# A change to a kernel

A Trainium2 kernel in raw Bass. Each change is traced through the code before it is run; then its result is given, and at the end why.

## The inputs

The reference program's inputs, by name, type and shape:

~~~text
L0_attn_x: float32 [4, 1024, 256]
L0_attn_wq: float32 [256, 256]
L0_attn_bq: float32 [256]
L0_attn_wk: float32 [256, 256]
L0_attn_bk: float32 [256]
L0_attn_wv: float32 [256, 256]
L0_attn_bv: float32 [256]
L0_attn_wo: float32 [256, 256]
L0_attn_bo: float32 [256]
L0_ffn_wqkv: float32 [2, 256, 1536]
L0_ffn_q_scale: float32 [2, 64]
L0_ffn_k_scale: float32 [2, 64]
L0_ffn_wo: float32 [2, 512, 256]
L0_ffn_ln_g: float32 [2, 256]
L0_ffn_ln_b: float32 [2, 256]
L0_ffn_w1: float32 [2, 256, 1364]
L0_ffn_b1: float32 [2, 1364]
L0_ffn_w2: float32 [2, 682, 256]
L0_ffn_b2: float32 [2, 256]
~~~

## The kernel

This version passes the check below. Parts that the changes do not touch are left out, as marked.

~~~python
import concourse.bass as bass
import numpy as np
from concourse import mybir
from contextlib import ExitStack
F32 = mybir.dt.float32
F32R = mybir.dt.float32r
BF16 = mybir.dt.bfloat16
ALU = mybir.AluOpType
ACT = mybir.ActivationFunctionType
AX = mybir.AxisListType
P = 128
B, T, D = 4, 1024, 256
KD = D // P
NT = T // P
CH = 512
NC = T // CH
TC = CH // P
H1, HD1 = 16, 16
HG = 4
NG = H1 // HG
GF = HG * HD1
VW = 32
TERMS = ((0, 0), (0, 1), (0, 2), (1, 0), (1, 1), (2, 0))
STK = len(TERMS) * HD1
DEPTH, H2, HD2, WIN = 2, 8, 64, 128
INNER = H2 * HD2
HID = int(D * 4 * 2 / 3)
QK_SCALE = 8.0
HT = -(-HID // P)
# ... lines 30 to 41 left out
    def __init__(self, sem, per, credit=0):
        self.sem, self.per, self.credit = sem, per, credit
    def of(self, iteration, item):
        return iteration * self.per + (item + 1 + self.credit)
def wait_apart(eng, passed, sem, value):
    eng.wait_ge(sem, value)
    eng.sem_inc(passed, 1)
def prepare(nc, x_all, ident, neg_half, passed, a):
    with ExitStack() as ctx:
        sb = lambda name, shape, dt=F32: ctx.enter_context(nc.sbuf_tensor(name, shape, dt))
        ps = lambda name, shape: ctx.enter_context(nc.psum_tensor(name, shape, F32))
        sem = lambda name: ctx.enter_context(nc.semaphore(name))
# ... lines 54 to 86 left out
        NI = NC * 2 * KD
# ... lines 88 to 91 left out
        mid_ready = Count(sem("mid_ready"), NI, 2)
# ... lines 93 to 140 left out
        def _(dve):
# ... lines 142 to 144 left out
            dve.sem_inc(mid_ready.sem, mid_ready.credit)
# ... lines 146 to 152 left out
            def averages(b):
                wait_apart(dve, passed, counted.sem, counted.of(b, NT - 1))
                for t in range(NT):
                    dve.bn_aggr(mean_var[:, t, :], stats[:, t, :]).then_inc(averaged.sem, 1)
            def take_over(b):
# ... lines 158 to 162 left out
                wait_apart(dve, passed, moved.sem, moved.of(b, 1))
            def normalise(b, t):
                dve.wait_ge(turned_ready.sem, turned_ready.of(b, t - 2))
                dve.tensor_scalar(xn[:, t % 2, :], x_all[:, bass.ds(b * NT + t, 1), :], mean[:, t:t + 1],
                                  rstd[:, t:t + 1], ALU.subtract, ALU.mult).then_inc(xn_ready.sem, 1)
# ... lines 168 to 176 left out
            def mid_low(b, i):
                dve.wait_ge(rest_ready.sem, rest_ready.of(b, i))
                dve.tensor_copy(parts[:, i % 4, 1, :], rest[:, i % 4, :]).then_inc(mid_ready.sem, 1)
                dve.wait_ge(mid_ready.sem, mid_ready.of(b, i))
# ... lines 181 to 210 left out
            dve.tensor_scalar(b_qk[:, 0:KD], b_qk[:, 0:KD], HD1 ** -0.5, None, ALU.mult).then_inc(scaled_bias, 1)
# ... lines 212 to 215 left out
        def _(pool):
            pool.sem_inc(rest_ready.sem, rest_ready.credit)
            def deviations(b):
                pool.wait_ge(averaged.sem, averaged.of(b, NT - 1))
                wait_apart(pool, passed, moved.sem, moved.of(b, -1))
# ... lines 221 to 264 left out
        def _(pe):
# ... lines 266 to 268 left out
            def turn(b, t):
                pe.wait_ge(xn_ready.sem, xn_ready.of(b, t))
                pe.wait_ge(xn_t_ready.sem, xn_t_ready.of(b, t - 2))
                for k in range(KD):
                    mm = pe.transpose(turned[t % 2][:, k * P:(k + 1) * P], xn[:, t % 2, k * P:(k + 1) * P], ident[:, :])
# ... lines 274 to 305 left out
NS = len(SETS)
# ... lines 307 to 309 left out
PIECES = [(qt, k0, min(CH, (qt + 1) * P - k0)) for qt in range(NT) for k0 in range(0, (qt + 1) * P, CH)]
NP = len(PIECES)
# ... lines 312 to 332 left out
def causal_attention(nc, x_all, ident, ident_b, causal_b, passed, a):
    with ExitStack() as ctx:
        sb = lambda name, shape, dt=F32: ctx.enter_context(nc.sbuf_tensor(name, shape, dt))
        ps = lambda name: ctx.enter_context(nc.psum_tensor(name, [P, CH], F32))
        sem = lambda name: ctx.enter_context(nc.semaphore(name))
# ... lines 338 to 346 left out
        inv_sum = sb("inv_sum", [P, NC, TC, HG])
# ... lines 348 to 357 left out
        s_ps = [ps(f"s_ps{i}") for i in range(3)]
        o_ps, ot_ps = ps("o_ps"), ps("ot_ps")
        shift_ps = ot_ps
        def count(name, items, credit=0):
            return Count(sem(name), SLOTS * items, credit)
        st_ready = count("st_ready", NS * HG)
        exp_done = count("exp_done", NS * HG, 8)
        masked = count("masked", len(DIAGONAL))
        pv_done = count("pv_done", NS, 3)
        s_ready = count("s_ready", NP * HG)
# ... lines 368 to 373 left out
        o_copied = count("o_copied", NC, 1)
# ... lines 375 to 465 left out
        def _(pe):
# ... lines 467 to 470 left out
            def score_piece(group, i):
                slot, h, (qt, k0, kw) = group[1], i // NP, PIECES[i % NP]
                pe.wait_ge(piece_done.sem, when(piece_done, group, NP * HG, i - 3))
                last = k0 + kw == (qt + 1) * P
                mm = pe.matmul(s_ps[i % 3][:, 0:kw], q_stack[0:STK, slot, h, qt * P:(qt + 1) * P],
                               k_stack[0:STK, slot, h, k0:k0 + kw], start=True, stop=not last)
                if last:
                    mm = pe.matmul(s_ps[i % 3][:, kw - P:kw], ident_b[:, :], causal_b[:, :], start=False, stop=True)
                mm.then_inc(s_ready.sem, 1)
# ... lines 480 to 483 left out
            def shifted_score(group, i):
# ... lines 485 to 489 left out
                pe.wait_ge(exp_done.sem, when(exp_done, group, NS * HG, i - 3))
# ... lines 491 to 493 left out
            def add_values(group, n):
# ... lines 495 to 497 left out
                pe.wait_ge(exp_done.sem, when(exp_done, group, NS * HG, n * HG + HG - 1))
                if n in DIAGONAL:
                    pe.wait_ge(masked.sem, when(masked, group, len(DIAGONAL), DIAGONAL.index(n)))
                if kt == 0:
                    pe.wait_ge(o_copied.sem, when(o_copied, group, NC, c - 1))
                for h in range(HG):
                    mm = pe.matmul(o_ps[h * VW:(h + 1) * VW, q0:CH], v_sb[:, slot, kt, h * VW:(h + 1) * VW],
                                   probs[:, n % 3, h, q0:CH], start=kt == 0, stop=kt == (c + 1) * TC - 1,
                                   tile_position=(0, h * VW))
                mm.then_inc(pv_done.sem, 1)
            def turn_output(group, c):
                pe.wait_ge(o_copied.sem, when(o_copied, group, NC, c))
                for j in range(TC):
                    mm = pe.transpose(ot_ps[:, j * P:(j + 1) * P], o_sb[:, c, j * P:(j + 1) * P], ident[:, :])
# ... lines 512 to 554 left out
        def _(act):
            for c in (exp_done, o_copied):
# ... lines 557 to 560 left out
            def exponential(group, i):
# ... lines 562 to 566 left out
                act.activation(probs[:, n % 3, h, q0:CH], st_ps[i % 3][:, q0:CH], ACT.Exp).then_inc(exp_done.sem, 1)
            def copy_output(group, c):
                act.wait_ge(pv_done.sem, when(pv_done, group, NS, (NS if c else TC) - 1))
                act.copy(o_sb[:, c, :], o_ps[:, :]).then_inc(o_copied.sem, 1)
            def high_parts(l):
# ... lines 572 to 574 left out
                for i in range(4):
                    cols = slice(i * PIECE, (i + 1) * PIECE)
# ... lines 577 to 596 left out
        def _(dve):
            for c in (piece_done, att_ready):
                dve.sem_inc(c.sem, c.credit)
            def reduce_piece(group, i):
                h, (qt, k0, kw) = i // NP, PIECES[i % NP]
                dve.wait_ge(s_ready.sem, when(s_ready, group, NP * HG, i))
                dve.tensor_reduce(piece_negmax[:, h, i % NP:i % NP + 1], s_ps[i % 3][:, 0:kw], AX.X, ALU.max,
# ... lines 604 to 606 left out
            def join(group, half):
                h = slice(half * HALF, (half + 1) * HALF)
# ... lines 609 to 618 left out
            def normalise(group, c):
                ot = ot_ps[:, :].rearrange("p (t h w) -> p t h w", t=TC, h=HG)
                dve.wait_ge(ot_ready.sem, when(ot_ready, group, NC, c))
                dve.reciprocal(inv_sum[:, c], ot[:, :, :, HD1]).then_inc(summed.sem, 1)
                dve.wait_ge(summed.sem, when(summed, group, NC, c))
                dve.wait_ge(att_stored[c], (group[0] * SLOTS + group[1]) * 16 + 16)
                dve.tensor_tensor(att[:, c], ot[:, :, :, 0:HD1],
                                  inv_sum[:, c].unsqueeze(3).to_broadcast([P, TC, HG, HD1]),
                                  ALU.mult).then_inc(att_ready.sem, 1)
# ... lines 628 to 645 left out
        def _(pool):
# ... lines 647 to 654 left out
            def low_parts(l):
                for i in range(4):
                    cols = slice(i * PIECE, (i + 1) * PIECE)
# ... lines 658 to 660 left out
            def group_work(group, previous, following):
                for n in DIAGONAL:
                    q0 = first_query(*SETS[n])
                    wait_apart(pool, passed, exp_done.sem, when(exp_done, group, NS * HG, n * HG + HG - 1))
# ... lines 665 to 674 left out
def project_causal(nc, x_all, ident, neg_half, passed, a):
    with ExitStack() as ctx:
        sb = lambda name, shape, dt=F32: ctx.enter_context(nc.sbuf_tensor(name, shape, dt))
        ps = lambda name: ctx.enter_context(nc.psum_tensor(name, [P, CH], F32))
        sem = lambda name: ctx.enter_context(nc.semaphore(name))
        count = lambda name, credit=0, per=NT: Count(sem(name), per, credit)
# ... lines 681 to 751 left out
        def _(pe):
# ... lines 753 to 755 left out
            def turn_att(b, t):
                pe.wait_ge(att_in[t % 4], b * (16 * NT // 4) + 16 * (t // 4 + 1))
                pe.wait_ge(att_t_ready.sem, att_t_ready.of(b, t - 2))
                for k in range(KD):
                    mm = pe.transpose(at_ps[t % 2][:, k * P:(k + 1) * P], att[:, t % 4, 2 * k:2 * k + 2, :], ident[:, :])
# ... lines 761 to 768 left out
            def turn_x(b, t):
                pe.wait_ge(xn_ready.sem, xn_ready.of(b, t))
                pe.wait_ge(xt_copied.sem, xt_copied.of(b, t - 2))
                for k in range(KD):
                    mm = pe.transpose(xt_ps[t % 2][:, k * P:(k + 1) * P], xn[:, t % 2, k * P:(k + 1) * P], ident[:, :])
# ... lines 774 to 800 left out
        def _(pool):
            def deviation(b, t):
                wait_apart(pool, passed, averaged.sem, averaged.of(b, t))
# ... lines 804 to 814 left out
        def _(dve):
# ... lines 816 to 826 left out
            def average(b, t):
                wait_apart(dve, passed, counted.sem, counted.of(b, t))
                dve.bn_aggr(mean_var[:, t % 4, :], stats[:, t % 2, :]).then_inc(averaged.sem, 1)
            def normalise(b, t):
                dve.wait_ge(rstd_ready.sem, rstd_ready.of(b, t))
                dve.wait_ge(xt_ready.sem, xt_ready.of(b, t - 2))
                dve.tensor_scalar(xn[:, t % 2, :], x1[:, t % 4, :], mean_var[:, t % 4, 0:1], rstd[:, t % 4:t % 4 + 1],
                                  ALU.subtract, ALU.mult).then_inc(xn_ready.sem, 1)
# ... lines 835 to 839 left out
PAIRS = H2 // 2
PW = 2 * WIN
WPC = CH // WIN
UNITS = NT * PAIRS
GROUPS = UNITS // 2
AHEAD = 3
PARTS = ((0, 0), (0, 1), (1, 0))
GS = 4
EARLY = 2
VR = 6
OUT_AT, NORM_AT = 5 * PAIRS + 1, 6 * PAIRS
LAST = DEPTH * B - 1
def place(u, h):
    q = u % PAIRS
    return q // 2 * 2 + h, q % 2
def layers(nc, ident, neg_half, passed, a):
    with ExitStack() as ctx:
        sb = lambda name, shape, dt=F32: ctx.enter_context(nc.sbuf_tensor(name, shape, dt))
        sem = lambda name: ctx.enter_context(nc.semaphore(name))
        count = lambda name, per, credit=0: Count(sem(name), per, credit)
        qkv_ps = ctx.enter_context(nc.psum_tensor("qkv_ps", [P, 3 * CH], F32))
        turn_ps, s0, s1, pt_ps, o_ps = [ctx.enter_context(nc.psum_tensor(n, [P, CH], F32))
                                        for n in ("turn_ps2", "s2_ps0", "s2_ps1", "pt_ps2", "o_ps2")]
        q_ps, v_ps, s_ps = qkv_ps[:, 0:2 * CH], qkv_ps[:, 2 * CH:3 * CH], (s0, s1)
        ln_ps = (qkv_ps[:, 0:CH], qkv_ps[:, CH:2 * CH])
        pair = ((s0, s1), (pt_ps, o_ps))
# ... lines 866 to 870 left out
        w_down = lambda part, j, m: w_ffn[:, part, DOWN0 + j * D + m * P:DOWN0 + j * D + (m + 1) * P]
        b_up = sb("b_up", [P, 2, HT])
        b_down = sb("b_down", [P, KD])
        ln_g = sb("ln_g", [P, KD])
        ln_b = sb("ln_b", [P, KD])
        head_scale = sb("head_scale", [P, 4, HD2])
        turn_by = sb("turn_by", [P, NT, 4, HD2])
        band = sb("band", [P, PW])
        x_in = sb("x_in", [P, KD, T + 1])
        x_mid = sb("x_mid", [P, KD, T + 1])
        squares = sb("squares", [P, 2 * INNER])
        inv_norm = sb("inv_norm", [P, 2 * H2])
        sum_sq = sb("sum_sq", [P, 2, 2 * H2])
        qn = sb("qn", [P, 2 * INNER])
        rot_c = sb("rot_c", [P, 2 * INNER])
        rot_s = sb("rot_s", [P, 2 * INNER])
        q_t = sb("q_t", [P, 2, PAIRS, P])
        k_t = sb("k_t", [P, PAIRS, T])
# ... lines 889 to 896 stand in the diff
        mean_var = sb("mean_var2", [P, NT, 2])
        var_eps = sb("var_eps2", [P, NT])
        rstd = sb("rstd2", [P, NT])
        hn = sb("hn", [P, TC, D])
        full_t = lambda k: hn[:, :, :].rearrange("p t d -> p (t d)")[:, k * CH:(k + 1) * CH]
        hn_t = sb("hn_t", [P, 2, KD, CH], F32R)
        gate = sb("gate", [P, GS, CH])
        hidden = sb("hidden", [P, 2, HT, CH], F32R)
        fin = sb("fin", [P, TC, D])
        qkv_weights_in = sem("qkv_weights_in")
        ffn_weights_in = sem("ffn_weights_in")
        parts_in = sem("parts_in")
        qkv_go = count("qkv_go", 1)
        tables_go = count("tables_go", 1)
        ffn_go = count("ffn_go", 1)
        x_loaded = sem("x_loaded")
        tables_in = sem("tables_in")
        pads = sem("pads")
        scaled_tables = count("scaled_tables", 1, 1)
        q_ready = count("q_ready", NT)
        v_ready = count("v_ready2", NT, 1)
        squared = count("squared", NT, 1)
        v_copied = count("v_copied2", NT, 1)
        summed = count("summed2", NT)
        clamped = count("clamped", NT, 1)
        inv_ready = count("inv_ready", NT)
        qn_ready = count("qn_ready", NT, 1)
        cos_ready = count("cos_ready", NT, 1)
        sin_ready = count("sin_ready", 4 * NT, 4)
        rot_ready = count("rot_ready", NT, 2)
        turned = count("turned2", 2 * NT, 4)
        turn_copied = count("turn_copied", 2 * NT, 1)
# ... lines 929 to 936 stand in the diff
        o_copied = count("o_copied2", NT, 1)
        wo_ready = count("wo_ready", NC * KD, 4)
        mid_ready = count("mid_ready2", NC * KD, 4)
        ln_ready = count("ln_ready", NC * 2)
        counted = count("counted2", NT)
        averaged = count("averaged2", NT)
        var_ready = count("var_ready2", NC)
        rstd_ready = count("rstd_ready2", NC)
        hn_ready = count("hn_ready", NT)
        back_ready = count("back_ready", NC * KD, 1)
        hn_t_ready = count("hn_t_ready", NC * KD, 1)
        hn_t_split = count("hn_t_split", NC * KD, 1)
        up_ready = count("up_ready", NC * HT)
        gelu_done = count("gelu_done", NC * HT)
        hidden_ready = count("hidden_ready", NC * HT, 2)
        hidden_high = count("hidden_high", NC * HT)
        hidden_split = count("hidden_split", NC * HT, GS)
        down_ready = count("down_ready", NC * KD)
        out_ready = count("out_ready", NC * KD, 2)
# ... lines 956 to 958 left out
        fin_added = count("fin_added", 2 * NC)
# ... lines 960 to 962 left out
        def _(sp):
            def load_qkv_weights(l):
                dmas = [(w_qkv[:, :, :], a["wqkv"][l].rearrange("(k p) n -> p k n", p=P))]
                half = HD2 // 2
                for j, name in ((0, "q_scale"), (2, "k_scale")):
                    dmas += [(head_scale[:, j, :], a[name][l].partition_broadcast(P)),
                             (head_scale[:, j + 1, 0:half], a[name][l, half:HD2].partition_broadcast(P)),
                             (head_scale[:, j + 1, half:HD2], a[name][l, 0:half].partition_broadcast(P))]
# ... lines 971 to 997 left out
            def store_fin(it, c):
                sp.wait_ge(fin_added.sem, fin_added.of(it - B, 2 * c + 1))
# ... lines 1000 to 1015 left out
            for it in range(DEPTH * B):
# ... lines 1017 to 1028 left out
                if it < LAST:
                    sp.wait_ge(rot_ready.sem, rot_ready.of(it, NT - 1))
                    load_tables()
                    sp.wait_ge(mid_ready.sem, mid_ready.of(it, NC * KD - 1))
# ... lines 1033 to 1039 left out
                if it < B:
                    for c in range(NC):
                        for k in range(KD):
                            sp.wait_ge(out_ready.sem, out_ready.of(it, c * KD + k))
# ... lines 1044 to 1056 left out
        def _(pe):
            for c in (v_ready, turned, s_ready, pt_ready, pv_done, wo_ready, back_ready):
                pe.sem_inc(c.sem, c.credit)
            pe.wait_ge(pads, 3)
            def project(it, w, part):
                if w == 0 and part == 0:
                    pe.wait_ge(qkv_go.sem, qkv_go.of(it, 0))
                    pe.wait_ge(hn_t_ready.sem, hn_t_ready.of(it, -1))
                if part < 2:
                    pe.wait_ge(qn_ready.sem, qn_ready.of(it, w - 1))
                else:
                    pe.wait_ge(v_copied.sem, v_copied.of(it, w - 1))
                for k in range(KD):
                    mm = pe.matmul(qkv_ps[:, part * CH:(part + 1) * CH], x_in[:, k, w * P:(w + 1) * P],
                                   w_qkv[:, k, part * INNER:(part + 1) * INNER], start=k == 0, stop=k == KD - 1)
                if part == 1:
                    mm.then_inc(q_ready.sem, 1)
                if part == 2:
                    mm.then_inc(v_ready.sem, 1)
            def final_tiles(it, c, j, bank):
                pe.wait_ge(out_ready.sem, out_ready.of(it, (c + 1) * KD - 1))
                for t in range(2):
                    for k in range(KD):
                        at = k + c * CH + (2 * j + t) * P
                        mm = pe.transpose(bank[:, (t * KD + k) * P:(t * KD + k + 1) * P], x_mid[:, k, at:at + P],
# ... lines 1082 to 1115 stand in the diff
                mm.then_inc(wo_ready.sem, 1)
            def tokens_first(it, c):
                pe.wait_ge(mid_ready.sem, mid_ready.of(it, (c + 1) * KD - 1))
                for t in range(TC):
                    for k in range(KD):
                        mm = pe.transpose(ln_ps[t // 2][:, (t % 2) * D + k * P:(t % 2) * D + (k + 1) * P],
                                          x_mid[:, k, c * CH + t * P:c * CH + (t + 1) * P], ident[:, :])
                    if t % 2:
                        mm.then_inc(ln_ready.sem, 1)
            def features_first(it, c):
                pe.wait_ge(hn_ready.sem, hn_ready.of(it, (c + 1) * TC - 1))
                for k in range(KD):
                    for t in range(TC):
                        mm = pe.transpose(ln_ps[k][:, t * P:(t + 1) * P], hn[:, t, k * P:(k + 1) * P],
                                          ident[:, :])
                    mm.then_inc(back_ready.sem, 1)
            def up(it, c, j):
                i = c * HT + j
                pe.wait_ge(hn_t_split.sem, hn_t_split.of(it, (c + 1) * KD - 1))
                if i == 0:
                    pe.wait_ge(s_masked.sem, s_masked.of(it, 2 * UNITS - 1))
                elif i == 1:
                    pe.wait_ge(pt_copied.sem, pt_copied.of(it, UNITS - 1))
                    pe.wait_ge(o_copied.sem, o_copied.of(it, NT - 1))
                elif i == HT:
                    pe.wait_ge(hidden_ready.sem, hidden_ready.of(it, i - 1))
                elif i == HT + 1:
                    pe.wait_ge(out_ready.sem, out_ready.of(it, KD - 1))
                elif i > 1:
                    pe.wait_ge(hidden_ready.sem, hidden_ready.of(it, i - 2))
                outs = [(0, j, P), (1, HT - 1 + j, P)] if j < HT - 1 else [(0, UT - 1, GL + HL)]
                for bank, tile, rows in outs:
                    steps = [(k, w, h) for k in range(KD) for w, h in PARTS]
                    for n, (k, w, h) in enumerate(steps):
                        mm = pe.matmul(up_pair(c, j)[bank][0:rows, :], w_up(w, k, tile)[:, 0:rows], hn_t[:, h, k, :],
                                       start=n == 0, stop=n == len(steps) - 1)
                mm.then_inc(up_ready.sem, 1)
# ... lines 1153 to 1159 stand in the diff
                    for h in range(2):
                        for kt in range(0 if w else 1, 2):
# ... lines 1162 to 1169 stand in the diff
                        pe.wait_ge(o_copied.sem, o_copied.of(it, w - 1))
                    for h in range(2):
                        for kt in range(0 if w else 1, 2):
                            for u in (2 * g, 2 * g + 1):
                                p, side = place(u, h)
                                head = 2 * p + side
                                mm = pe.matmul(o_ps[side * HD2:(side + 1) * HD2, p * P:(p + 1) * P],
                                               v_sb[:, (w - 1 + kt) % VR, head * HD2:(head + 1) * HD2],
                                               p_t[:, u % 4, h, kt, :], start=kt == (0 if w else 1), stop=kt == 1,
                                               tile_position=(0, side * HD2))
# ... lines 1180 to 1194 stand in the diff
                        project_out(it, 0, u - OUT_AT)
                    if u == NORM_AT:
                        tokens_first(it, 0)
                    if u == NORM_AT + 5:
                        features_first(it, 0)
                    if u == UNITS:
                        up(it, 0, 0)
                    if u >= 4 and u % 2 == 0:
                        values((u - 4) // 2)
            def feed_forward(it, more):
                def down(c, m):
                    pe.wait_ge(hidden_split.sem, hidden_split.of(it, (c + 1) * HT - 2))
                    steps = [(j, w, h) for j in range(HT) for w, h in PARTS]
                    for n, (j, w, h) in enumerate(steps):
                        rows = P if j < HT - 1 else HL
                        if n == (HT - 1) * len(PARTS):
                            pe.wait_ge(hidden_split.sem, hidden_split.of(it, (c + 1) * HT - 1))
                        mm = pe.matmul(pair[c][m][:, :], w_down(w, j, m)[0:rows], hidden[0:rows, h, j, :],
                                       start=n == 0, stop=n == len(steps) - 1)
# ... lines 1214 to 1218 left out
                def turn_next(j):
                    if more:
                        if it >= B and j == 0:
                            pe.wait_ge(fin_added.sem, fin_added.of(it - B, 0))
# ... lines 1223 to 1231 left out
                project_next(0)
                down(0, 1)
                up(it, 1, 0)
                up(it, 1, 1)
                if it >= B:
                    pe.wait_ge(turn_copied.sem, turn_copied.of(it, 2 * NT - 1))
                    final_tiles(it, 0, 0, turn_ps)
                project_next(1)
                turn_next(0)
                up(it, 1, 2)
                turn_next(1)
                up(it, 1, 3)
                up(it, 1, 4)
                if it >= B:
                    if more:
                        pe.wait_ge(turn_copied.sem, turn_copied.of(it + 1, 1))
                    else:
                        pe.wait_ge(fin_added.sem, fin_added.of(it - B, 0))
                    final_tiles(it, 0, 1, turn_ps)
# ... lines 1251 to 1258 stand in the diff
                    for j in range(2):
                        final_tiles(it, 1, j, ln_ps[j])
            for w in range(AHEAD):
                for part in range(3):
                    project(0, w, part)
# ... lines 1264 to 1271 stand in the diff
            attention(LAST)
            feed_forward(LAST, False)
        @block.scalar
        def _(act):
            for c in (squared, v_copied, turn_copied, pt_copied, o_copied, hn_t_ready):
                act.sem_inc(c.sem, c.credit)
            def square(it, w):
                act.wait_ge(q_ready.sem, q_ready.of(it, w))
                act.wait_ge(clamped.sem, clamped.of(it, w - 1))
                act.activation(squares[:, :], q_ps, ACT.Square).then_inc(squared.sem, 1)
            def copy_v(it, w):
                act.wait_ge(v_ready.sem, v_ready.of(it, w))
                if w >= VR:
                    act.wait_ge(pv_done.sem, pv_done.of(it, (w - VR + 2) * PAIRS // 2 - 1))
                act.copy(v_sb[:, w % VR, :], v_ps).then_inc(v_copied.sem, 1)
            def copy_turned(it, w, j):
                act.wait_ge(turned.sem, turned.of(it, 2 * w + j))
                if j == 0:
                    act.wait_ge(s_ready.sem, s_ready.of(it, (w - 1) * PAIRS - 1))
# ... lines 1291 to 1302 stand in the diff
                    for out in (full_t(k), hn_t[:, 0, k, :]):
                        ins = act.activation(out, ln_ps[k], ACT.Identity, bias=ln_b[:, k:k + 1], scale=ln_g[:, k:k + 1])
                    ins.then_inc(hn_t_ready.sem, 1)
            def attention(it):
                def copy_probs(u):
                    k0 = 0 if u // PAIRS else 1
                    act.wait_ge(pt_ready.sem, pt_ready.of(it, u))
                    act.wait_ge(pv_done.sem, pv_done.of(it, u // 2 - 2))
                    act.copy(p_t[:, u % 4, :, k0:2, :],
                             pt_ps[:, :].rearrange("p (h k t) -> p h k t", h=2, k=2)[:, :, k0:2, :])\
                       .then_inc(pt_copied.sem, 1)
                def copy_output(w):
                    act.wait_ge(pv_done.sem, pv_done.of(it, (w + 1) * PAIRS // 2 - 1))
                    if w == 0:
                        act.wait_ge(wo_ready.sem, wo_ready.of(it, -1))
                    act.copy(o_t[:, :, w * P:(w + 1) * P], o_ps[:, :].rearrange("p (h t) -> p h t", h=PAIRS))\
                       .then_inc(o_copied.sem, 1)
                for u in range(UNITS + 3):
                    w, p = u // PAIRS, u % PAIRS
                    if 2 <= u < UNITS + 2:
                        copy_probs(u - 2)
                    if EARLY <= u < UNITS:
# ... lines 1325 to 1331 left out
                    if u >= PAIRS + 2 and (u - 2) % PAIRS == 0:
                        copy_output((u - 2) // PAIRS - 1)
                    if u == NORM_AT + 6:
                        scale_norm(it, 0)
            def feed_forward(it, more):
                def gelu(c, j):
# ... lines 1338 to 1340 left out
                    act.wait_ge(hidden_split.sem, hidden_split.of(it, i - GS))
# ... lines 1342 to 1344 left out
                def high(c, j):
                    rows = P if j < HT - 1 else HL
                    act.wait_ge(hidden_ready.sem, hidden_ready.of(it, c * HT + j))
# ... lines 1348 to 1373 left out
                if more:
                    for u in range(EARLY):
# ... lines 1376 to 1382 left out
            for u in range(EARLY):
# ... lines 1384 to 1390 left out
        def _(pool):
# ... lines 1392 to 1397 left out
            pool.affine_select(out=band[:, 0:WIN], in_=band[:, 0:WIN], compare_op=ALU.is_ge, fill=BIG, base=0,
                               pattern=[[1, WIN]], channel_multiplier=-1).then_inc(pads, 1)
            pool.affine_select(out=band[:, WIN:PW], in_=band[:, WIN:PW], compare_op=ALU.is_ge, fill=BIG, base=0,
                               pattern=[[-1, WIN]], channel_multiplier=1).then_inc(pads, 1)
            def scale_tables(it):
                pool.wait_ge(tables_go.sem, tables_go.of(it, 0))
                for w in range(NT):
                    ins = pool.tensor_tensor(turn_by[:, w], turn_by[:, w], head_scale[:, :, :], ALU.mult)
                ins.then_inc(scaled_tables.sem, 1)
                pool.wait_ge(scaled_tables.sem, scaled_tables.of(it, 0))
            def norms(it, w):
                wait_apart(pool, passed, summed.sem, summed.of(it, w))
# ... lines 1410 to 1413 left out
            def rotate(it, w):
                pool.wait_ge(qn_ready.sem, qn_ready.of(it, w))
                pool.wait_ge(turned.sem, turned.of(it, 2 * w - 1))
                heads = lambda t, j: t[:, j * INNER:(j + 1) * INNER].rearrange("p (h d) -> p h d", h=H2)
                for j in range(2):
                    ins = pool.tensor_tensor(heads(rot_c, j), heads(qn, j), turn_by[:, w, 2 * j, :].unsqueeze(1)
                                             .to_broadcast([P, H2, HD2]), ALU.mult)
                ins.then_inc(cos_ready.sem, 1)
                pool.wait_ge(cos_ready.sem, cos_ready.of(it, w))
                pool.wait_ge(sin_ready.sem, sin_ready.of(it, 4 * w + 3))
                pool.tensor_tensor(rot_c[:, :], rot_c[:, :], rot_s[:, :], ALU.add).then_inc(rot_ready.sem, 1)
            def deviations(it, c):
                t = slice(c * TC, (c + 1) * TC)
                wait_apart(pool, passed, averaged.sem, averaged.of(it, (c + 1) * TC - 1))
# ... lines 1428 to 1445 left out
                if more:
                    first_windows(it + 1)
            def load_ffn_weights(l):
                for part in range(2):
                    pool.dma_start(w_ffn[:, part, :], a["ffn_weights"][l, part]).then_inc(parts_in, 16)
            first_windows(0)
            load_ffn_weights(0)
            for it in range(B - 1):
                attention(it)
                feed_forward(it, True)
            attention(B - 1)
            feed_forward(B - 1, True)
            pool.wait_ge(down_ready.sem, down_ready.of(B - 1, NC * KD - 1))
            load_ffn_weights(1)
            for b in range(B - 1):
                attention(b + B)
                feed_forward(b + B, True)
            attention(LAST)
            feed_forward(LAST, False)
        @block.vector
        def _(dve):
            for c in (qn_ready, sin_ready, s_masked, mid_ready, hn_t_split, hidden_ready, hidden_split, out_ready):
                dve.sem_inc(c.sem, c.credit)
            dve.wait_ge(pads, 5)
            heads = lambda t: t.rearrange("p (h d) -> p h d", d=HD2)
            def sums(it, w):
                dve.wait_ge(squared.sem, squared.of(it, w))
                dve.wait_ge(clamped.sem, clamped.of(it, w - 1))
                dve.tensor_reduce(sum_sq[:, 0, :], heads(squares[:, :]), AX.X, ALU.add).then_inc(summed.sem, 1)
            def unit_vectors(it, w):
                dve.wait_ge(inv_ready.sem, inv_ready.of(it, w))
                dve.wait_ge(cos_ready.sem, cos_ready.of(it, w - 1))
                dve.wait_ge(sin_ready.sem, sin_ready.of(it, 4 * w - 1))
                dve.tensor_tensor(heads(qn[:, :]), heads(q_ps), inv_norm[:, :].unsqueeze(2)
                                  .to_broadcast([P, 2 * H2, HD2]), ALU.mult).then_inc(qn_ready.sem, 1)
            def times_sin(it, w):
                if w == 0:
                    dve.wait_ge(scaled_tables.sem, scaled_tables.of(it, 0))
                dve.wait_ge(qn_ready.sem, qn_ready.of(it, w))
                dve.wait_ge(rot_ready.sem, rot_ready.of(it, w - 1))
                half = HD2 // 2
                for j in range(2):
                    src = heads(qn[:, j * INNER:(j + 1) * INNER])
                    dst = heads(rot_s[:, j * INNER:(j + 1) * INNER])
                    for to in range(2):
                        o, i = slice(to * half, (to + 1) * half), slice((1 - to) * half, (2 - to) * half)
                        dve.tensor_tensor(dst[:, :, o], src[:, :, i], turn_by[:, w, 2 * j + 1, o].unsqueeze(1)
                                          .to_broadcast([P, H2, half]), ALU.mult).then_inc(sin_ready.sem, 1)
            def mask_scores(it, u):
                k0 = 0 if u // PAIRS else WIN
                for h in range(2):
                    if h == 0:
                        wait_apart(dve, passed, s_ready.sem, s_ready.of(it, u))
                        wait_apart(dve, passed, pt_ready.sem, pt_ready.of(it, u - 4))
                    dve.tensor_tensor_reduce(p_sb[:, u % 4, h, k0:PW], s_ps[u % 2][:, h * PW + k0:(h + 1) * PW],
                                             band[:, k0:PW], 1.0, BIG, ALU.add, ALU.min,
                                             negmax[:, u % 4, h:h + 1]).then_inc(s_masked.sem, 1)
            def residual(it, c, m):
# ... lines 1504 to 1507 left out
                s = slice(m + c * CH, m + (c + 1) * CH)
                dve.tensor_tensor(x_mid[:, m, s], ln_ps[m], x_in[:, m, s], ALU.add).then_inc(mid_ready.sem, 1)
            tile = lambda t: ln_ps[t % TC // 2][:, (t % 2) * D:(t % 2 + 1) * D]
            def statistics(it, c, half):
# ... lines 1512 to 1515 left out
                if half:
                    wait_apart(dve, passed, counted.sem, counted.of(it, (c + 1) * TC - 1))
                    for t in range(c * TC, (c + 1) * TC):
                        dve.bn_aggr(mean_var[:, t, :], stats[:, t, :]).then_inc(averaged.sem, 1)
            def normalise(it, c, half):
                dve.wait_ge(averaged.sem, averaged.of(it, (c + 1) * TC - 1))
                dve.wait_ge(rstd_ready.sem, rstd_ready.of(it, c))
                dve.wait_ge(hn_t_split.sem, hn_t_split.of(it, c * KD - 1))
                for t in range(c * TC + 2 * half, c * TC + 2 * half + 2):
                    dve.tensor_scalar(hn[:, t % TC, :], tile(t), mean_var[:, t, 0:1], rstd[:, t:t + 1],
                                      ALU.subtract, ALU.mult).then_inc(hn_ready.sem, 1)
            def split_norm(it, c):
                for k in range(KD):
                    dve.wait_ge(hn_t_ready.sem, hn_t_ready.of(it, c * KD + k))
                    dve.tensor_tensor(hn_t[:, 1, k, :], full_t(k), as_float(hn_t[:, 0, k, :]), ALU.subtract)\
                       .then_inc(hn_t_split.sem, 1)
            def final_add(it, c, j, bank):
                dve.wait_ge(fin_turned.sem, fin_turned.of(it - B, 2 * c + j))
                dve.wait_ge(x1_in, 16 * ((it - B) * NC + c + 1))
                tiles = fin[:, 2 * j:2 * j + 2, :]
# ... lines 1536 to 1561 stand in the diff
                        times_sin(it, w + 2)
                    if OUT_AT < u <= OUT_AT + KD:
                        residual(it, 0, u - OUT_AT - 1)
                    if u in (NORM_AT + 1, NORM_AT + 2):
                        statistics(it, 0, u - NORM_AT - 1)
                    if u in (NORM_AT + 3, NORM_AT + 4):
                        normalise(it, 0, u - NORM_AT - 3)
                    if u == NORM_AT + 7:
                        split_norm(it, 0)
            def feed_forward(it, more):
                def gated(c, j):
                    rows = P if j < HT - 1 else HL
                    dve.wait_ge(gelu_done.sem, gelu_done.of(it, c * HT + j))
                    slot = gate[0:rows, (c * HT + j) % GS, :]
                    dve.scalar_tensor_tensor(out=slot, in0=up_pair(c, j)[0][0:rows, :], scalar=b_up[0:rows, 0, j:j + 1],
                                             in1=slot, op0=ALU.add, op1=ALU.mult).then_inc(hidden_ready.sem, 1)
                def low(c, j):
                    rows = P if j < HT - 1 else HL
                    dve.wait_ge(hidden_high.sem, hidden_high.of(it, c * HT + j))
                    dve.tensor_tensor(hidden[0:rows, 1, j, :], gate[0:rows, (c * HT + j) % GS, :],
                                      as_float(hidden[0:rows, 0, j, :]), ALU.subtract).then_inc(hidden_split.sem, 1)
                def output(c, m):
                    dve.wait_ge(down_ready.sem, down_ready.of(it, c * KD + m))
                    s = slice(m + c * CH, m + (c + 1) * CH)
                    dve.scalar_tensor_tensor(out=x_mid[:, m, s], in0=pair[c][m][:, :], scalar=b_down[:, m:m + 1],
                                             in1=x_mid[:, m, s], op0=ALU.add, op1=ALU.add).then_inc(out_ready.sem, 1)
# ... lines 1588 to 1607 left out
                for j in range(HT):
# ... lines 1609 to 1611 left out
                    if it >= B and j in (1, 4):
                        final_add(it, 0, j // 4, turn_ps)
# ... lines 1614 to 1629 left out
                if not more:
                    for j in range(2):
                        final_add(it, 1, j, ln_ps[j])
# ... lines 1633 to 1637 left out
            for u in range(EARLY):
# ... lines 1639 to 1644 left out
def build(nc, a):
    with ExitStack() as ctx:
        sb = lambda name, shape, dt=F32: ctx.enter_context(nc.sbuf_tensor(name, shape, dt))
        ident = sb("ident", [P, P])
# ... lines 1649 to 1651 left out
        passed = ctx.enter_context(nc.semaphore("passed"))
        zeroed = ctx.enter_context(nc.semaphore("zeroed"))
        drawn = ctx.enter_context(nc.semaphore("drawn"))
        with nc.Block() as block:
            @block.gpsimd
            def _(pool):
                pool.memset(ident[:, :], 0.0).then_inc(zeroed, 1)
# ... lines 1659 to 1662 left out
                for m in (ident, ident_b):
# ... lines 1664 to 1668 left out
        with nc.sbuf_tensor("x_all", [P, B * NT, D], F32) as x_all:
            prepare(nc, x_all, ident, neg_half, passed, a)
            causal_attention(nc, x_all, ident, ident_b, causal_b, passed, a)
            project_causal(nc, x_all, ident, neg_half, passed, a)
        layers(nc, ident, neg_half, passed, a)
def rotary_tables():
    f = np.float32
    half = np.arange(0, HD2, 2, dtype=f)
    inv_freq = (f(1.0) / f(10000.0) ** (half / f(HD2))).astype(f)
    t = np.arange(T, dtype=f)
    angle = t[:, None] * inv_freq[None, :]
    base = ((half + f(0.4 * HD2)) / f(1.4 * HD2)).astype(f)
    power = ((t - f(T // 2)) / f(WIN // 2)).astype(f)
    scale = base[None, :] ** power[:, None]
    twice = lambda x: np.concatenate([x, x], axis=-1)
    sign = np.where(np.arange(HD2) < HD2 // 2, f(-1), f(1))
# ... lines 1685 to 1709 left out
~~~

## The check

Each version is built for the chip and then run in the instruction-level simulator with its race detector on. The run must end, and the outputs must be finite and agree with the reference within bounds. A version can fail by a data race, a semaphore race, a deadlock, NaN or inf, wrong values, a read of memory that it has not written, or a refusal by the build. The simulator fills memory that was never written with NaN and refuses most reads of bytes that still belong to an earlier tile.

## Change 1, to the kernel above

~~~diff
--- before.py
+++ after.py
@@ -889,8 +889,8 @@
         v_sb = sb("v_tok", [P, VR, INNER])
         p_sb = sb("p_sb", [P, 4, 2, PW])
         negmax = sb("negmax2", [P, 4, 2])
-        total = sb("total", [P, 4, 2])
-        inv_total = sb("inv_total", [P, 4, 2])
+        total = sb("total", [P, 2, PAIRS, 2])
+        inv_total = sb("inv_total", [P, 2, PAIRS, 2])
         p_t = sb("p_t", [P, 4, 2, 2, P])
         o_t = sb("o_t", [P, PAIRS, T])
         stats = sb("stats2", [P, NT, 6])
@@ -929,8 +929,9 @@
         s_ready = count("s_ready2", UNITS, 8)
         s_masked = count("s_masked", 2 * UNITS, 4)
         exp_done = count("exp_done2", 2 * UNITS)
-        inv_sum = count("inv_sum", UNITS)
-        scaled = count("scaled", 2 * UNITS)
+        inv_sum = count("inv_sum", NT, 2)
+        spread = count("spread", NT)
+        o_scaled = count("o_scaled", NT)
         pt_ready = count("pt_ready", UNITS, 4)
         pt_copied = count("pt_copied", UNITS, 1)
         pv_done = count("pv_done2", GROUPS, 2)
@@ -1082,34 +1083,38 @@
                                           ident[:, :])
                 mm.then_inc(fin_turned.sem, 1)
             def turn(it, w, j):
-                if it > B and 1 <= w <= 3 and j == 0:
-                    pe.wait_ge(fin_added.sem, fin_added.of(it - 1 - B, w))
+                if it > B and w == 2 and j == 0:
+                    pe.wait_ge(fin_added.sem, fin_added.of(it - 1 - B, 3))
+                if w >= 3 and j == 0:
+                    pe.wait_ge(o_scaled.sem, o_scaled.of(it, w - 3))
                 pe.wait_ge(rot_ready.sem, rot_ready.of(it, w))
                 pe.wait_ge(turn_copied.sem, turn_copied.of(it, 2 * w + j - 1))
                 for p in range(PAIRS):
                     mm = pe.transpose(turn_ps[:, p * P:(p + 1) * P],
                                       rot_c[:, j * INNER + p * P:j * INNER + (p + 1) * P], ident[:, :])
                 mm.then_inc(turned.sem, 1)
-            def scores(it, u):
-                w = u // PAIRS
+            def scores(it, g):
+                w = 2 * g // PAIRS
                 pe.wait_ge(turn_copied.sem, turn_copied.of(it, 2 * w + 1))
-                pe.wait_ge(s_masked.sem, s_masked.of(it, 2 * u - 3))
-                if u == 0:
+                pe.wait_ge(s_masked.sem, s_masked.of(it, 4 * g - 1))
+                if g == 0:
                     pe.wait_ge(hidden_ready.sem, hidden_ready.of(it, -1))
                 k0 = max(0, w - 1) * P
                 for h in range(2):
-                    p, side = place(u, h)
-                    r = slice(side * HD2, (side + 1) * HD2)
-                    mm = pe.matmul(s_ps[u % 2][:, (h + 1) * PW - ((w + 1) * P - k0):(h + 1) * PW],
-                                   q_t[r, w % 2, p, :], k_t[r, p, k0:(w + 1) * P], start=True, stop=True)
-                mm.then_inc(s_ready.sem, 1)
+                    for u in (2 * g, 2 * g + 1):
+                        p, side = place(u, h)
+                        r = slice(side * HD2, (side + 1) * HD2)
+                        mm = pe.matmul(s_ps[side][:, (h + 1) * PW - ((w + 1) * P - k0):(h + 1) * PW],
+                                       q_t[r, w % 2, p, :], k_t[r, p, k0:(w + 1) * P], start=True, stop=True)
+                        if h:
+                            mm.then_inc(s_ready.sem, 1)
             def project_out(it, c, m):
                 if c == 0 and m == 0:
                     pe.wait_ge(ffn_go.sem, ffn_go.of(it, 0))
                     pe.wait_ge(qn_ready.sem, qn_ready.of(it, NT - 1))
                 if c == 1 and m == 0:
                     pe.wait_ge(hn_t_ready.sem, hn_t_ready.of(it, KD - 1))
-                pe.wait_ge(o_copied.sem, o_copied.of(it, (c + 1) * WPC - 1))
+                pe.wait_ge(o_scaled.sem, o_scaled.of(it, (c + 1) * WPC - 1))
                 for k in range(INNER // P):
                     mm = pe.matmul(ln_ps[m], w_out[:, k, m * P:(m + 1) * P],
                                    o_t[:, k, c * CH:(c + 1) * CH], start=k == 0, stop=k == INNER // P - 1)
@@ -1153,7 +1158,7 @@
             def attention(it):
                 def turn_probs(u):
                     w = u // PAIRS
-                    pe.wait_ge(scaled.sem, scaled.of(it, 2 * u + 1))
+                    pe.wait_ge(exp_done.sem, exp_done.of(it, 2 * u + 1))
                     pe.wait_ge(pt_copied.sem, pt_copied.of(it, u - 1))
                     if u == 0:
                         pe.wait_ge(out_ready.sem, out_ready.of(it, -1))
@@ -1162,8 +1167,19 @@
                             mm = pe.transpose(pt_ps[:, (h * 2 + kt) * P:(h * 2 + kt + 1) * P],
                                               p_sb[:, u % 4, h, kt * P:(kt + 1) * P], ident[:, :])
                     mm.then_inc(pt_ready.sem, 1)
+                def spread_sums(w):
+                    pe.wait_ge(inv_sum.sem, inv_sum.of(it, w))
+                    pe.wait_ge(turn_copied.sem, turn_copied.of(it, 2 * min(w + 2, NT - 1) + 1))
+                    for p in range(PAIRS):
+                        for side in range(2):
+                            mm = pe.matmul(turn_ps[side * HD2:(side + 1) * HD2, p * P:(p + 1) * P],
+                                           inv_total[:, w % 2, p, side:side + 1].to_broadcast([P, HD2]), ident[:, :],
+                                           start=True, stop=True, tile_position=(0, side * HD2))
+                    mm.then_inc(spread.sem, 1)
                 def values(g):
                     w = 2 * g // PAIRS
+                    if it > B and g == 0:
+                        pe.wait_ge(fin_added.sem, fin_added.of(it - 1 - B, 2))
                     pe.wait_ge(pt_copied.sem, pt_copied.of(it, 2 * g + 1))
                     pe.wait_ge(v_copied.sem, v_copied.of(it, w))
                     if 2 * g % PAIRS == 0:
@@ -1180,15 +1196,19 @@
                     mm.then_inc(pv_done.sem, 1)
                 for u in range(UNITS + 3):
                     w, p = u // PAIRS, u % PAIRS
-                    if EARLY <= u < UNITS:
-                        scores(it, u)
+                    if EARLY <= u < UNITS and u % 2 == 0:
+                        scores(it, u // 2)
                     if 2 <= u < UNITS + 2:
                         turn_probs(u - 2)
                     if p < 2 and w + 1 < NT:
                         turn(it, w + 1, p)
-                    if it > B and u in (2, 6):
-                        pe.wait_ge(turn_copied.sem, turn_copied.of(it, 2 * w + 3))
-                        final_tiles(it - 1, 1, w, turn_ps)
+                    if it > B and u == 1:
+                        final_tiles(it - 1, 1, 0, o_ps)
+                    if it > B and u == 2:
+                        pe.wait_ge(turn_copied.sem, turn_copied.of(it, 3))
+                        final_tiles(it - 1, 1, 1, turn_ps)
+                    if u >= PAIRS + 2 and (u - 2) % PAIRS == 0:
+                        spread_sums((u - 2) // PAIRS - 1)
                     if p >= 1 and w + AHEAD < NT:
                         project(it, w + AHEAD, p - 1)
                     if OUT_AT <= u < OUT_AT + KD:
@@ -1251,8 +1271,7 @@
                 up(it, 1, 5)
                 project_next(2)
                 if more:
-                    for u in range(EARLY):
-                        scores(it + 1, u)
+                    scores(it + 1, 0)
                 down(1, 0)
                 down(1, 1)
                 if not more:
@@ -1264,8 +1283,7 @@
                 if w == 0:
                     turn(0, 0, 0)
                     turn(0, 0, 1)
-            for u in range(EARLY):
-                scores(0, u)
+            scores(0, 0)
             for it in range(LAST):
                 attention(it)
                 feed_forward(it, True)
@@ -1291,12 +1309,14 @@
                 dst = q_t[:, w % 2, :, :] if j == 0 else k_t[:, :, w * P:(w + 1) * P]
                 act.copy(dst, turn_ps[:, :].rearrange("p (h t) -> p h t", h=PAIRS)).then_inc(turn_copied.sem, 1)
             def exponentials(it, u):
-                k0 = 0 if u // PAIRS else WIN
+                w, k0 = u // PAIRS, 0 if u // PAIRS else WIN
+                if u % PAIRS == 0:
+                    act.wait_ge(inv_sum.sem, inv_sum.of(it, w - 2))
                 for h in range(2):
                     act.wait_ge(s_masked.sem, s_masked.of(it, 2 * u + h))
                     act.activation(p_sb[:, u % 4, h, k0:PW], p_sb[:, u % 4, h, k0:PW], ACT.Exp, scale=-1.0,
                                    bias=negmax[:, u % 4, h:h + 1],
-                                   accum_out=total[:, u % 4, h:h + 1]).then_inc(exp_done.sem, 1)
+                                   accum_out=total[:, w % 2, place(u, h)[0], place(u, h)[1]:place(u, h)[1] + 1]).then_inc(exp_done.sem, 1)
             def scale_norm(it, c):
                 act.wait_ge(back_ready.sem, back_ready.of(it, (c + 1) * KD - 1))
                 for k in range(KD):
@@ -1536,26 +1556,29 @@
                 dve.tensor_tensor(tiles, bank[:, :].rearrange("p (t d) -> p t d", t=2), tiles, ALU.add)\
                    .then_inc(fin_added.sem, 1)
             def attention(it):
-                def invert_sums(u):
-                    dve.wait_ge(exp_done.sem, exp_done.of(it, 2 * u + 1))
-                    dve.reciprocal(inv_total[:, u % 4, :], total[:, u % 4, :]).then_inc(inv_sum.sem, 1)
-                def scale_probs(u):
-                    k0 = 0 if u // PAIRS else WIN
-                    wait_apart(dve, passed, inv_sum.sem, inv_sum.of(it, u))
-                    for h in range(2):
-                        dve.tensor_scalar(p_sb[:, u % 4, h, k0:PW], p_sb[:, u % 4, h, k0:PW],
-                                          inv_total[:, u % 4, h:h + 1], None, ALU.mult).then_inc(scaled.sem, 1)
-                for u in range(UNITS + 1):
+                def invert_sums(w):
+                    dve.wait_ge(exp_done.sem, exp_done.of(it, 2 * (w + 1) * PAIRS - 1))
+                    if w >= 2:
+                        dve.wait_ge(spread.sem, spread.of(it, w - 2))
+                    dve.reciprocal(inv_total[:, w % 2], total[:, w % 2]).then_inc(inv_sum.sem, 1)
+                def scale_output(w):
+                    dve.wait_ge(spread.sem, spread.of(it, w))
+                    dve.wait_ge(o_copied.sem, o_copied.of(it, w))
+                    window = o_t[:, :, w * P:(w + 1) * P]
+                    dve.tensor_tensor(window, turn_ps[:, :].rearrange("p (h t) -> p h t", h=PAIRS), window, ALU.mult)\
+                       .then_inc(o_scaled.sem, 1)
+                for u in range(UNITS + 4):
                     w, p = u // PAIRS, u % PAIRS
                     if p == 3 and w + AHEAD < NT:
                         sums(it, w + AHEAD)
                     if EARLY <= u < UNITS:
                         mask_scores(it, u)
-                    if u:
-                        invert_sums(u - 1)
-                        scale_probs(u - 1)
-                    if it > B and u in (3, 7):
-                        final_add(it - 1, 1, w, turn_ps)
+                    if u >= PAIRS + 1 and (u - 1) % PAIRS == 0:
+                        invert_sums((u - 1) // PAIRS - 1)
+                    if u >= PAIRS + 3 and (u - 3) % PAIRS == 0:
+                        scale_output((u - 3) // PAIRS - 1)
+                    if it > B and u in (1, 3):
+                        final_add(it - 1, 1, u // 2, turn_ps if u // 2 else o_ps)
                     if p == 0 and w + 2 < NT:
                         unit_vectors(it, w + 2)
                     if p == 1 and w + 2 < NT:
~~~

### Trace

1. Hunks in order.
- `total`, `inv_total` become [P, 2, PAIRS, 2], indexed by window parity, pair and side.
- Counts: `inv_sum` becomes NT items with credit 2. `spread` and `o_scaled` are new with NT items and no credit. `scaled` goes.
- `turn`: the `fin_added` wait is kept only at w == 2, and an `o_scaled` wait is added at w >= 3.
- `scores` takes a group g of two units and writes `s_ps[side]`.
- `project_out` waits on `o_scaled` instead of `o_copied`.
- `turn_probs` waits on `exp_done`. `spread_sums` is new: matmuls into `turn_ps`. `values` gets a `fin_added` wait at g == 0.
- PE loop: scores at even u, final tiles at u = 1 (`o_ps`) and u = 2 (`turn_ps`), `spread_sums` at u = 6, 10, ..., 34.
- The early `scores` calls become one call with g = 0.
- ACT `exponentials`: wait on `inv_sum` at each window start, and `accum_out` into the new `total`.
- DVE: per-window `invert_sums` and `scale_output`, loop to UNITS + 4, final adds at u = 1 and 3.

2. Sizes. `total` was 4*2*4 = 32 bytes per partition and is now 2*4*2*4 = 64, and `inv_total` likewise. Growth is small: 64 bytes per partition in all.

3. Group scores. `place(u, h)` gives side = u % 2 and p = (u%4)//2*2 + h. For g = 0: h = 0 covers u = 0 (p 0, side 0) and u = 1 (p 0, side 1); h = 1 covers p 1 on both sides. Bank `s_ps[side]` equals the `s_ps[u % 2]` that `mask_scores` reads. Row tiles 0-63 and 64-127 go to different banks, so no row-tile collision arises. `s_ready` rises once per unit, in order u = 2g then 2g+1; each increment follows both of that unit's matmuls, and the Trainium skill's TensorE page says matmuls complete in program order.

4. Can the bank be overwritten early? `s_masked.of(it, 4 * g - 1)` covers both halves of unit 2g-1. For g = 0, it = 0 the value is 0 + (-1+1+4) = 4, and DVE's opening loop includes `s_masked` and adds its credit 4. At g = 1 the value is 8, met by masks of units 0 and 1. Last, g = 15: item 59, unit 29's second half. DVE masks unit 2g-1 with `s_ready` of that unit and `pt_ready` of 2g-5 required, both of which PE issued before trip 2g. No circle there.

5. `p_sb` without the scaling. `turn_probs(u)` waits `exp_done.of(it, 2u+1)`, both exponentials of unit u. `mask_scores` of u+4 waits `pt_ready` of u, which covers the reads of `p_sb` and, through the exponential, of `negmax`. Slot reuse stays ordered.

6. Now the new ACT wait: `if u % PAIRS == 0: act.wait_ge(inv_sum.sem, inv_sum.of(it, w - 2))`. `Count.of` returns `iteration * self.per + (item + 1 + self.credit)`. For it = 0, u = 0, w = 0: 0*8 + (-2 + 1 + 2) = 1. For w = 1: 2. For w = 2: 3, intended as credit 2 plus one real inversion. The scheme therefore needs 2 added to the semaphore at the start. Who adds it?

7. Credits are never applied by `Count.__init__`, which only stores them; each engine body adds them with `sem_inc(c.sem, c.credit)`. The lists in `layers`:
- PE: `(v_ready, turned, s_ready, pt_ready, pv_done, wo_ready, back_ready)`.
- ACT: `(squared, v_copied, turn_copied, pt_copied, o_copied, hn_t_ready)`.
- DVE: `(qn_ready, sin_ready, s_masked, mid_ready, hn_t_split, hidden_ready, hidden_split, out_ready)`.
None holds `inv_sum`, though DVE is its producer. No hunk touches these lines. The start of the pool body (1392 to 1397) is left out, but it too is unchanged; before the change `inv_sum` had credit 0 and was incremented by DVE, so it had no cause to be in that list. `clamped`, `cos_ready`, `rot_ready` and `scaled_tables` are the other credited counts absent from the printed lists.

8. Can a real increment reach 1 first? The only printed one is `dve.reciprocal(inv_total[:, w % 2], total[:, w % 2]).then_inc(inv_sum.sem, 1)`. `invert_sums(0)` runs at DVE trip u = 5 and waits `exp_done.of(0, 7)` = 8, the eight exponentials of window 0. ACT's first exponential sits behind `inv_sum >= 1`. ACT waits for DVE's inversion, and DVE waits for ACT's exponentials.

9. Following the stall: ACT stops before exponential 0. PE's `turn_probs(0)` needs `exp_done` >= 2 and stops at trip 2. DVE masks on until `pt_ready` of unit 0 or an earlier unmet wait. Nothing else raises `inv_sum`. The wait is on every path, since u = 0 is always executed for it = 0. Even past that point, `spread_sums(w)` would need w + 3 while only w + 1 increments had arrived.

10. Remaining places, for a second fault. `spread_sums`: lhsT is `inv_total[:, w % 2, p, side:side+1]` broadcast to [P, 64], rhs is the identity, so output row m, column n is inv[n]. It lands on partitions side*64 and block p, the layout of `o_ps` for head 2p + side. Each matmul is a whole group with start, and nothing accumulates across them.

11. `turn_ps` sharing: spread(0) at u = 6 waits `turn_copied` item 5, and turns of window 2 were issued at u = 4 and 5. `turn(it, 3, 0)` at u = 8 waits `o_scaled` 0, which DVE supplies at trip 7. The last spread, w = 7 at u = 34, is read at DVE trip 35, inside range(36), and `project_out(it, 1, 0)` waits `o_scaled` 7 ahead of the feed-forward uses of `turn_ps`.

12. Final tiles: `o_ps` is filled at u = 1, after `out_ready` of the last output; `values(0)` at u = 4 waits `fin_added` item 2. The `turn_ps` tiles at u = 2 wait `turn_copied` 3, and `turn` at w = 2 waits `fin_added` 3, which DVE gives at trip 3. Both close.

13. `scale_output` takes one PSUM input and one SBUF input in fp32, and waits on both `spread` and `o_copied`. It is legal for VectorE. `inv_total` parity reuse is guarded by `spread` of w - 2, and `total` reuse by the ACT wait of step 6.

14. Weighing: the data paths examined close, and the uncredited `inv_sum` does not. It is met at the first exponential of `layers`, on every schedule, before any wrong value could leave. The forecast is a hang: ACT at `inv_sum >= 1` against DVE at `exp_done >= 8`. The only uncertainty is the unseen pool opening.

Verdict before the run: it deadlocks (chance of passing: 4 in 100).

### Result

The version deadlocked.

~~~text
DeadlockException: Deadlock detected!
simulate(): machine quiescent with 23 timeline(s) still parked — deadlock:
  Core 0: DVE waits for PE, PE waits for ACT, ACT waits for DVE.
  Core 0: DVE is stuck at I-25035 (EventSemaphore, just before kernel.py:1520): s_ready2 (Sem204) is 10 and must be >= 11. PE I-12821 (Matmult, kernel.py:1107) would add 1, but comes 9 instructions after I-12810, where PE is stuck; 253 more instructions would add to it.
  Core 0: PE is stuck at I-12810 (Matmult, kernel.py:1093): turn_copied (Sem203) is 3 and must be >= 4. ACT I-20837 (Tenso
~~~

## Trying a fix

Steps 6 to 9 found it: nobody adds `inv_sum`'s credit of 2. The cut message shows DVE at `s_ready2` 10 of 11 and PE at `turn_copied` 3 of 4; its cycle sends ACT back to DVE. The producer's opening list must supply that credit.

~~~diff
--- before.py
+++ after.py
@@ -1485,5 +1485,5 @@
         @block.vector
         def _(dve):
-            for c in (qn_ready, sin_ready, s_masked, mid_ready, hn_t_split, hidden_ready, hidden_split, out_ready):
+            for c in (qn_ready, sin_ready, s_masked, inv_sum, mid_ready, hn_t_split, hidden_ready, hidden_split, out_ready):
                 dve.sem_inc(c.sem, c.credit)
             dve.wait_ge(pads, 5)
~~~

With 2 added at the start, ACT's waits for 1 and 2 pass, and window 2 waits for the first real inversion at 3. `spread_sums(0)` also finds its 3. Real increments follow the credit on DVE, so no semaphore race is expected. The risk is a fault that the hang hid: `turn_ps` reuse between the last spreads, or the earlier final additions against left-out loads. Those orders appear to close, so passing is likely. Chance of passing: 85 in 100.

The patched version passed the check.

The run confirms that the patched version ends, free of reported races, with outputs within bounds; it was not run on a chip. The patch cures the fault: it adds the credit that the scheme counts on, orders nothing further and gives up no part of the change. "Nobody adds" in the cause rested partly on the left-out pool opening. No run tested the earlier final additions or the shared `turn_ps` alone.

## Why change 1 failed

The rule that decides the case comes from the code: `Count` only stores a credit, and the credit counts only once an engine adds it with `sem_inc`. Before the change `inv_sum` had credit 0 and `exponentials` did not wait on it, so these lines needed none. A chip would hang too: the Trainium skill's page on debugging hangs names unsatisfiable semaphore waits as a cause.

The trace in hindsight. The forecast was right. Steps 6 to 8 decided it, and they hold.

Step 9 is false in "stops at trip 2": PE stops in trip 1, at `turn(0, 1, 1)`, before it reaches `turn_probs(0)`. The stop of DVE is the "earlier unmet wait" that the step left unnamed: `mask_scores` of unit 2, whose scores PE would issue in trip 2.

Step 14 is false in "against DVE at `exp_done >= 8`": DVE never reached `invert_sums(0)`.

Step 7 left the pool opening open. The message is cut before it names the semaphore at which ACT is stuck, so that this is `inv_sum` rests on the code and on the patch. The patch only adds 2 to `inv_sum` and the version then passes, which shows that nothing left out had supplied that credit. Step 11 rests partly on left-out lines for the place of `project_out(it, 1, 0)`.

To carry over. When a change gives a semaphore count a start credit or a wait on a negative item, find the `sem_inc` that adds that credit. Where it is missing and the first real increment depends on the new wait, neither can ever happen; with the credit in place that dependence is harmless, as in the patched version.
